# A change to a kernel

A Trainium2 kernel in raw Bass. Each change is traced through the code before it is run; then its result is given, and at the end why.

## The inputs

From the reference program:

~~~python
kernel_name = 'mk_prb_d2_jaxref_r8_95a273'
~~~

The reference program's inputs, by name, type and shape:

~~~text
L0_attn_x: float32 [2, 1024, 256]
L0_attn_W_rvk: float32 [768, 256]
L0_attn_W_out: float32 [256, 256]
L0_attn_time_decay: float32 [256]
L0_attn_time_first: float32 [256]
L0_ffn_Wr: float32 [256, 4]
L0_ffn_br: float32 [4]
L0_ffn_Wg: float32 [4, 256, 1024]
L0_ffn_Wu: float32 [4, 256, 1024]
L0_ffn_Wd: float32 [4, 1024, 256]
L1_attn_block_values: float32 [128, 64, 64, 16]
L1_attn_cols: int32 [128]
L1_attn_rows: int32 [128]
L1_ffn_weight: float32 [256, 256]
L1_ffn_rram_variation: float32 [256, 256]
~~~

## The kernel

This version passes the check below. Parts that the changes do not touch are left out, as marked.

~~~python
from contextlib import ExitStack
import numpy as np
import concourse.bass as bass
from concourse import mybir
F32 = mybir.dt.float32
I32 = mybir.dt.int32
F32R = mybir.dt.float32r
ALU = mybir.AluOpType
ACT = mybir.ActivationFunctionType
AX = mybir.AxisListType
ds = bass.ds
P = 128
BATCH, SEQ, C = 2, 1024, 256
NT = BATCH * SEQ // P
KC = C // P
NE, FF = 4, 1024
KF = FF // P
MT = NT + NE - 1
LOADS = MT + 2
QT = 512
ROUNDS = BATCH * SEQ // QT
NBLK, BS, KS = 128, 64, 16
NROW = SEQ // BS
TAPS = KS // 2
XW = C + KS
SUPERS = 4
MACROS = 2 * SUPERS
BW = KS * BS // 2
MW = 2 * BW
TRASH = MACROS * TAPS * 2
RING = 4
TH_X, TH_W, SC_W = 0.33, 0.2, 0.6
# ... lines 33 to 35 left out
STATE = 5
RP = 6
# ... lines 38 to 40 left out
def build(nc, x, w_rvk, w_out, decay, first, w_r, b_r, w_g, w_u, w_d, blocks, cols, rows, w_t, rram, out):
    x_v = x.rearrange("(i p) c -> p i c", p=P)
    out_v = out.rearrange("(i p) c -> p i c", p=P)
    slots_x = nc.dram_tensor("slots_x", (LOADS * P, C), F32).ap()
    slots_y = nc.dram_tensor("slots_y", (MT * P, C), F32).ap()
    with ExitStack() as ctx:
        place = {}
        def sb(name, shape, dt=F32):
            place[name] = -(-nc.sbuf_base // 32) * 32
            return ctx.enter_context(nc.sbuf_tensor(name, shape, dt))
        def over(name, base, first_col, cols_):
            return nc.alloc_sbuf_tensor_at(name, [P, cols_], F32R, offset=place[base] + 4 * first_col)[:, :]
# ... lines 53 to 58 left out
        assert 2 * per_r == per_e and ROUNDS == 4
        big = sb("big", [P, NE * per_e + per_r + STATE * (QT + 1) + 2 * QT])
        up_at, down_at = KC * FF, 2 * KC * FF
        kvr_loop = big[:, (NE - 1) * per_e:NE * per_e + per_r].rearrange("p (j c a t) -> p j c a t",
                                                                       j=ROUNDS - 1, c=KC, a=3)
        kvr0 = sb("kvr0", [P, 1, KC, 3, QT])
        at = 0
        def part(cols_):
# ... lines 67 to 69 left out
            return big[:, at - cols_:at]
        xc = part(NT * XW).rearrange("p (b i u) -> p b i u", b=BATCH, i=NROW // 2)
        yg_at = at
        yg = part(NT * C).rearrange("p (i c) -> p i c", i=NT)
        tr = sb("tr", [P, KC, NT * P])
        acc_cols = MACROS * MW
        acc = sb("acc", [P, acc_cols + MW])
        x_in = big[:, 0:NT * C].rearrange("p (i c) -> p i c", i=NT)
        xn = big[:, per_e:per_e + NT * C].rearrange("p (i c) -> p i c", i=NT)
        acc_runs = acc[:, :].rearrange("p (g o) -> p g o", o=BS)
        acc_slots = acc[:, 0:acc_cols].rearrange("p (g w) -> p g w", g=MACROS)
        ring = sb("ring", [P, RING, BW])
        w2 = [w.rearrange("p (h j m) -> p h j m", h=2, j=TAPS)
              for w in (kvr0[:, :, :, :, :].rearrange("p a c q t -> p (a c q t)")[:, 0:2 * MW],
                        ring[:, :, :].rearrange("p n w -> p (n w)"), acc[:, 0:2 * MW], acc[:, 2 * MW:4 * MW])]
        spare = part(MW).rearrange("p (h j o) -> p h j o", h=2, j=TAPS)
        halved = part(2 * MW).rearrange("p (h j q o) -> p h j q o", h=2, j=TAPS, q=2)
        wk = big[:, NE * per_e:]
        opq = wk[:, per_r:per_r + STATE * (QT + 1)].rearrange("p (a t) -> p a t", a=STATE)
        o0 = per_r + STATE * (QT + 1)
        b1, b2 = (wk[:, o0 + n * QT:o0 + (n + 1) * QT] for n in range(2))
# ... lines 91 to 98 left out
        th = sb("th", [P, 2, 512])
# ... lines 100 to 105 left out
        wrvk_sb = big[:, w_at:w_at + KC * 3 * C].rearrange("p (k c) -> p k c", k=KC)
        wr_sb = sb("wr_sb", [P, KC, NE])
        br_sb = sb("br_sb", [P, NE])
        dec = sb("dec", [P, KC])
        wv = sb("wv", [P, KC])
        uv = sb("uv", [P, KC])
        carry = sb("carry", [P, KC, ROUNDS + 2, STATE])
# ... lines 113 to 125 stand in the diff
        cols_i = sb("cols_i", [P, NBLK], I32)
        rc_i = sb("rc_i", [P, 2], I32)
        slot_i = sb("slot_i", [P, NBLK], I32)
        spill = sb("spill", [P, NBLK])
        lower = sb("lower", [P, 1])
        rp_i = sb("rp_i", [P, 2], I32)
        cp_i = sb("cp_i", [P, NBLK], I32)
        own_half = sb("own_half", [P, NBLK])
# ... lines 134 to 136 left out
        pos_i = sb("pos_i", [P, NT], I32)
        eid_i = sb("eid_i", [P, LOADS], I32)
        used_i = sb("used_i", [P, 1], I32)
        top_w = sb("top_w", [P, NT])
        stats = sb("stats", [P, NT, 6])
        mv = sb("mv", [P, NT, 2])
        ve = sb("ve", [P, NT])
        eps = sb("eps", [P, 1])
# ... lines 145 to 151 stand in the diff
        e2 = 2 * per_e
        x_hi = over("x_hi", "tr", 0, NT * P * KC).rearrange("p (k n) -> p k n", k=KC)
        x_lo = over("x_lo", "big", e2, NT * P * KC).rearrange("p (k n) -> p k n", k=KC)
        w_hi = over("w_hi", "big", e2 + NT * P * KC, KC * 3 * C).rearrange("p (k c) -> p k c", k=KC)
        w_lo = over("w_lo", "big", w_at, KC * 3 * C).rearrange("p (k c) -> p k c", k=KC)
        wr_2 = over("wr_2", "big", e2 + NT * P * KC + KC * 3 * C, KC * 2 * NE).rearrange("p (k e) -> p k e", k=KC)
        assert NT * P * KC + KC * 3 * C + KC * 2 * NE <= per_e
# ... lines 159 to 174 stand in the diff
        key = b2[:, 128:256]
        odd = key
        same = b2[:, 256:384]
        tmp = b2[:, 384:512]
# ... lines 179 to 184 left out
        keyc, seenc, firstc, fidx, gid, rowf, colf = (sm[:, n:n + 1] for n in range(7))
        pg = [bank("pg0"), bank("pg1")]
        pu = [bank("pu0"), bank("pu1")]
        pt = [bank("pt0"), bank("pt1")]
# ... lines 189 to 195 stand in the diff
        s_x = [sem(f"s_x{n}") for n in range(4)]
        s_c = sem("s_c")
        s_az = sem("s_az")
        s_wr = sem("s_wr")
# ... lines 200 to 203 left out
        s_k = sem("s_k")
# ... lines 205 to 208 left out
        s_w2 = sem("s_w2")
        s_xo = sem("s_xo")
        s_tp = sem("s_tp")
        s_ta = sem("s_ta")
        s_tv = sem("s_tv")
        s_wh = sem("s_wh")
        s_wl = sem("s_wl")
        s_lg = sem("s_lg")
        s_sub = sem("s_sub")
        s_el = sem("s_el")
        s_oh = sem("s_oh")
        s_cn = sem("s_cn")
        s_pi = sem("s_pi")
        s_pos = sem("s_pos")
# ... lines 223 to 270 left out
        s_sd2 = sem("s_sd2")
        s_sm = sem("s_sm")
        s_ws = [sem(f"s_ws{n}") for n in range(SUPERS)]
        s_sp = sem("s_sp")
# ... lines 275 to 287 stand in the diff
            def step(eng, ins):
                ins.then_inc(s, 1)
                count[0] += 1
                eng.wait_ge(s, count[0])
# ... lines 292 to 295 left out
        TAIL = LOOP + ROUND_TILES * (ROUNDS - 1)
        MAYBE = MT - 2
        LATE_LOADS = TAIL + 1
        def rest(eng, tile_, finish):
            used = eng.value_load(used_i[0:1, 0:1], min_val=NT, max_val=MT)
# ... lines 301 to 309 left out
        def skip_counts(eng, pairs_):
            for s_, now, _ in pairs_:
                eng.wait_ge(s_, now)
            for s_, _, more in pairs_:
                eng.sem_inc(s_, more)
        @block.sync
        def _(sp):
            def load_x(n):
# ... lines 318 to 326 stand in the diff
            sp.dma_start(rows_i[:, :], rows.partition_broadcast(P)).then_inc(s_c, 16)
            sp.dma_start(cols_i[:, :], cols.partition_broadcast(P)).then_inc(s_c, 16)
            sp.dma_start(rc_i[:, 0:1], rows.unsqueeze(1)).then_inc(s_c, 16)
            sp.dma_start(rc_i[:, 1:2], cols.unsqueeze(1)).then_inc(s_c, 16)
            sp.wait_ge(s_k, 1)
            sp.dma_start(slots_x.rearrange("(i p) c -> p i c", p=P),
                         zero.unsqueeze(1).to_broadcast([P, LOADS, C])).then_inc(s_zf, 16)
            sp.dma_start(slots_y[MAYBE * P:MT * P, :].rearrange("(i p) c -> p i c", p=P),
                         zero.unsqueeze(1).to_broadcast([P, MT - MAYBE, C])).then_inc(s_zf, 16)
            def load_part(e, part_):
                w = big[:, e * per_e:(e + 1) * per_e]
# ... lines 338 to 341 left out
            def load_chunk(e, part_, q):
                w = big[:, e * per_e:(e + 1) * per_e]
# ... lines 344 to 350 left out
                sp.dma_start(to, from_).then_inc(s_we[e], 16)
            def expert_here(e):
                sp.wait_ge(s_we[e], 16 * (CHUNKS if e else 3))
# ... lines 354 to 361 stand in the diff
            sp.wait_ge(s_sc, 16 * NT)
            sp.dma_start(xs[:, :], slots_x[0:P, :]).then_inc(s_xs, 16)
            full = NBLK // RING
# ... lines 365 to 378 left out
            sp.wait_ge(s_rv, RP * ROUNDS)
# ... lines 380 to 386 left out
            sp.wait_ge(s_wk, UNIT * KC * (ROUNDS - 1))
# ... lines 388 to 416 left out
        def _(g):
            step = stepper(s_k)
            step(g, g.memset(zero, 0.0))
            step(g, g.memset(eps[:, :], EPS))
            step(g, g.memset(ones[:, :], 1.0))
            step(g, g.memset(ident[:, :], 0.0))
            step(g, g.memset(lower[0:64, :], 0.0))
            step(g, g.memset(lower[64:128, :], 1.0))
            step(g, g.affine_select(out=ident[:, :], in_=ident[:, :], compare_op=ALU.not_equal, fill=1.0,
                                    base=0, pattern=[[-1, P]], channel_multiplier=1))
            step(g, g.affine_select(out=before[:, :], in_=ones[:, :], compare_op=ALU.is_gt, fill=0.0,
                                    base=0, pattern=[[1, P]], channel_multiplier=-1))
            step(g, g.affine_select(out=after, in_=ones[:, :], compare_op=ALU.is_gt, fill=0.0,
                                    base=0, pattern=[[-1, P]], channel_multiplier=1))
            step(g, g.iota(iota, pattern=[[1, P]], base=0, channel_multiplier=0,
                           allow_small_or_imprecise_dtypes=True))
            step(g, g.iota(iota_r, pattern=[[-1, P]], base=P, channel_multiplier=0,
                           allow_small_or_imprecise_dtypes=True))
            step(g, g.iota(starts[:, :], pattern=[[P, NT]], base=0, channel_multiplier=0,
# ... lines 436 to 448 stand in the diff
            for i in range(NT):
# ... lines 450 to 456 stand in the diff
                if not first_add:
                    g.wait_ge(s_ba, n)
                a = acc_runs[:, ds(slot, TAPS, 2), :]
                g.tensor_tensor(a, a, ring[:, place, :].rearrange("p (j o) -> p j o", j=TAPS), ALU.add)\
# ... lines 461 to 471 left out
            for i in range(NT):
                if i == 4:
                    g.memset(xc[:, :, :, 0:KS - 1], 0.0).then_inc(s_zz, 1)
                g.indirect_dma_start(out=yg[:, i, :], out_offset=None, in_=slots_y,
                                     in_offset=bass.IndirectOffsetOnAxis(ap=pos_i[:, i:i + 1], axis=0))\
                    .then_inc(s_gy[i // 4], 16)
        @block.scalar
        def _(a):
# ... lines 480 to 486 stand in the diff
                a.activation(ve[:, 4 * m:4 * m + 4], mv[:, 4 * m:4 * m + 4, 1], ACT.Sqrt, bias=eps[:, 0:1])\
                    .then_inc(s_sd, 1)
            def normal(m):
                a.wait_ge(s_rs, m + 1)
                for i in range(4 * m, 4 * m + 4):
                    a.activation(xn[:, i, :], x_in[:, i, :], ACT.Identity, bias=nmr[:, i:i + 1],
# ... lines 493 to 515 stand in the diff
            a.activation(wv[:, :], dec[:, :], ACT.Exp).then_inc(s_cu, 1)
            def piece(j, p, src):
                c, kind = p // 3, p % 3
                a.wait_ge(s_rv, RP * j + p + 1)
                dst = (kvr_loop[:, j - 1] if j else kvr0[:, 0])[:, c, kind, :]
                if kind == 2:
                    a.activation(dst, src[:, :], ACT.Tanh, scale=0.5).then_inc(s_re, 1)
                else:
                    a.activation(dst, src[:, :], ACT.Copy).then_inc(s_re, 1)
            def exps(n, c):
                a.wait_ge(s_wk, UNIT * n + 3)
                a.activation(b2, b1, ACT.Relu).then_inc(s_ex, 1)
                a.activation(b3, b1, ACT.Relu, scale=-1.0).then_inc(s_ex, 1)
# ... lines 529 to 533 left out
            def scaled(n, c):
                a.wait_ge(s_wk, UNIT * n + 6)
                a.activation(fade, opq[:, 3, 1:QT + 1], ACT.Copy, scale=cab[:, 1, c:c + 1]).then_inc(s_ex, 1)
            def load_slot_tile(s):
                a.dma_start(xs[:, :], slots_x[ds(s * P, P), :]).then_inc(s_xs, 16)
            def slot_tile_out(s, par):
                a.wait_ge(s_xt, s + 1)
                a.activation(xs_t[:, par, :, :], py[:, C:C + KC * P].rearrange("p (k n) -> p k n", k=KC), ACT.Copy)\
                    .then_inc(s_xe, 1)
                load_slot_tile(s + 1)
            def half_t(s, f):
                a.wait_ge(s_tr, 2 * s + f + 1)
                a.activation(h_t[:, 4 * f:4 * f + 4, :], pt[0][:, :].rearrange("p (k n) -> p k n", k=4), ACT.Copy)\
                    .then_inc(s_ht, 1)
            def tanh(s, f):
                a.wait_ge(s_gu, 2 * s + f + 1)
                a.activation(th[:, f, :], pg[f][:, :], ACT.Tanh, scale=0.5).then_inc(s_th, 1)
            def y_out(s, par, reuse):
                a.wait_ge(s_y, s + 1)
                a.wait_ge(s_ys[par], reuse + 16)
                a.activation(y_sb[:, par, :], py[:, 0:C], ACT.Copy).then_inc(s_ye, 1)
# ... lines 555 to 571 left out
            for q in range(RP * ROUNDS):
                if q == SOFTMAX_AT:
                    a.wait_ge(s_sub, 1)
                    a.activation(ex, lg, ACT.Exp).then_inc(s_el, 1)
                if q == EXPS_AT:
# ... lines 577 to 582 left out
                piece(q // RP, q % RP, ring_banks[q % 5])
            slot_tile_out(0, 0)
            def all_tiles(unit):
                tile(0, 0, unit((1, 1)), first_tile=True)
                tile(1, 1, late=unit((1, 1)), stored=0)
                with a.Fori(0, ROUNDS - 1) as it:
# ... lines 589 to 593 left out
                for s in range(TAIL, MAYBE):
                    if s == LATE_LOADS:
                        a.wait_ge(s_wk, UNIT * 2 * ROUNDS)
# ... lines 597 to 602 left out
            a.wait_ge(s_pos, 1)
            e9 = a.value_load(eid_i[0:1, E3_TILE:E3_TILE + 1], min_val=0, max_val=NE - 1)
            with a.If(e9 > NE - 2):
                exps(1, 1)
                scaled(1, 1)
                with a.Fori(1, ROUNDS) as j:
# ... lines 609 to 634 left out
            for i in range(NT):
                a.wait_ge(s_qt, i + 1)
                a.activation(xqt_r[:, :, col_of(i):col_of(i) + P],
                             four[i % 2][:, 0:KC * P].rearrange("p (k n) -> p k n", k=KC), ACT.Copy).then_inc(s_qe, 1)
# ... lines 639 to 656 stand in the diff
                w0 = (2 - kind) * C + c * P
                parts = [(w, src, k) for k in range(KC) for w, src in ((w_hi, x_hi), (w_lo, x_hi), (w_hi, x_lo))]
                for n, (w, src, k) in enumerate(parts):
                    mm = t.matmul(dst[:, :], w[:, k, w0:w0 + P], src[:, k, j * QT:(j + 1) * QT],
                                  start=(n == 0), stop=(n == len(parts) - 1))
                mm.then_inc(s_rv, 1)
            def logits(m):
                t.wait_ge(s_ta, 2 * m + 2)
                t.wait_ge(s_tv, 2 * m + 2)
                for i in range(4 * m, 4 * m + 4):
                    for q, (src, k) in enumerate((src, k) for src in (x_hi, x_lo) for k in range(KC)):
                        mm = t.matmul(py[:, 2 * NE * i:2 * NE * i + 2 * NE], src[:, k, col_of(i):col_of(i) + P],
                                      wr_2[:, k, :], start=(q == 0), stop=(q == 2 * KC - 1))
                mm.then_inc(s_lg, 1)
            def pieces(q0, q1):
# ... lines 672 to 708 stand in the diff
                        mm = t.matmul(dst[:, :], xs_t[:, par, k, :],
                                      big[:, ds(e * per_e + (w_at + k * FF + 512 * f), 512)],
                                      start=(k == 0), stop=(k == KC - 1))
                mm.then_inc(s_gu, 1)
            def turn_h(s, f, first_half=False):
# ... lines 714 to 716 left out
                for k in range(4):
                    q = 4 * f + k
                    mm = t.transpose(pt[0][:, k * P:(k + 1) * P], h[:, q * P:(q + 1) * P], ident[:, :])
                mm.then_inc(s_tr, 1)
            def turn_slots(s, py_free=None):
# ... lines 722 to 724 left out
                for k in range(KC):
                    mm = t.transpose(py[:, C + k * P:C + (k + 1) * P], xs[:, k * P:(k + 1) * P], ident[:, :])
                mm.then_inc(s_xt, 1)
            def down(s, after_turn=0):
                e = t.value_load(eid_i[0:1, ds(s, 1)], min_val=0, max_val=NE - 1)
# ... lines 730 to 732 left out
                for k in range(KF):
                    mm = t.matmul(py[:, 0:C], h_t[:, k, :], big[:, ds(e * per_e + (down_at + k * C), C)],
                                  start=(k == 0), stop=(k == KF - 1))
                mm.then_inc(s_y, 1)
            def tile(s, par, first_tile=False, py_free=None):
                e = t.value_load(eid_i[0:1, ds(s, 1)], min_val=0, max_val=NE - 1)
# ... lines 739 to 749 left out
                if first_tile:
                    t.wait_ge(s_re, RP * ROUNDS)
# ... lines 752 to 754 left out
            t.wait_ge(s_pos, 1)
            t.wait_ge(s_cv, 1)
            t.wait_ge(s_re, RP * ROUNDS)
# ... lines 758 to 760 left out
            with t.Fori(0, ROUNDS - 1) as it:
# ... lines 762 to 773 left out
            t.wait_ge(s_wk, UNIT * 2 * ROUNDS)
            def attend(i):
                t.matmul(eight[i // 2][:, C * (i % 2):C * (i % 2) + C], ident[:, :], x1[:, i, :],
                         start=True, stop=False)
                for k in range(KC):
                    mm = t.matmul(eight[i // 2][:, C * (i % 2):C * (i % 2) + C], tr[:, k, col_of(i):col_of(i) + P], wout_sb[:, k, :],
                                  start=False, stop=(k == KC - 1))
                mm.then_inc(s_at, 1)
# ... lines 782 to 787 left out
            def dense(i):
# ... lines 789 to 791 left out
                dst = four[2 + i % 2][:, 0:C]
                parts = [(k, w) for k in range(KC) for w in (wt_hi, wt_lo)]
                for n, (k, w) in enumerate(parts):
                    mm = t.matmul(dst, xqt_r[:, k, col_of(i):col_of(i) + P],
                                  w[:, k, :], start=(n == 0), stop=(n == 2 * KC - 1))
                mm.then_inc(s_f, 1)
            t.wait_ge(s_zz, 1)
            t.wait_ge(s_ba, NBLK)
            for b in range(BATCH):
# ... lines 801 to 803 left out
                for s in range(SUPERS):
                    t.wait_ge(s_ws[s], 64)
                    c = t.value_load(scol_i[0:1, s:s + 1], min_val=0, max_val=NROW // 2 - 1)
                    for tap in range(KS):
                        mm = t.matmul(eight[SUPERS * b + s][:, 0:C], w2[s][:, tap % 2, tap // 2, :],
                                      xc[:, b, ds(c, 1), tap:tap + C].rearrange("p a u -> p (a u)"),
                                      start=(tap == 0), stop=(tap == KS - 1))
                    mm.then_inc(s_z1, 1)
            many = t.value_load(pairs_i[0:1, 0:1], min_val=0, max_val=NBLK)
            with t.If(many > SUPERS):
                t.wait_ge(s_za, 2 * SUPERS)
                t.sem_inc(s_sp, 1)
                with t.Fori(0, NBLK) as n:
                    c = t.value_load(cp_i[0:1, ds(n, 1)], min_val=0, max_val=NROW // 2 - 1)
                    t.wait_ge(s_sm, n * 2 + 2)
                    t.wait_ge(s_sv, n + 1)
                    for tap in range(KS):
                        mm = t.matmul(pt[0][:, :].rearrange("p (b u) -> p b u", b=BATCH),
# ... lines 822 to 824 left out
                    mm.then_inc(s_sp, 1)
            t.wait_ge(s_w1, 1)
            t.wait_ge(s_za, SUPERS)
            for i in range(NT):
                t.wait_ge(s_xq, i // 8 + 1)
# ... lines 830 to 837 stand in the diff
            dense(NT - 1)
        @block.vector
        def _(v):
            step = stepper(s_p)
            def moments(m):
                own = range(4 * m, 4 * m + 4)
                v.wait_ge(s_x[m], 16)
                for i in own:
                    ins = v.bn_stats(stats[:, i, :], x_in[:, i, :])
                step(v, ins)
                for i in own:
                    ins = v.bn_aggr(mv[:, i, :], stats[:, i, :])
                ins.then_inc(s_ve, 1)
            def scales(m):
                own = slice(4 * m, 4 * m + 4)
                v.wait_ge(s_sd, m + 1)
                step(v, v.reciprocal(rstd[:, own], ve[:, own]))
                v.scalar_tensor_tensor(out=nmr[:, own], in0=mv[:, own, 0], scalar=-1.0, in1=rstd[:, own],
                                       op0=ALU.mult, op1=ALU.mult).then_inc(s_rs, 1)
            def low(n):
# ... lines 858 to 893 stand in the diff
            step(v, v.scalar_tensor_tensor(out=key, in0=slot_i[:, :], scalar=float(NROW), in1=cp_i[:, :],
                                           op0=ALU.mult, op1=ALU.add))
            step(v, v.scalar_tensor_tensor(out=keyc, in0=rp_i[:, 0:1], scalar=float(NROW), in1=rp_i[:, 1:2],
                                           op0=ALU.mult, op1=ALU.add))
# ... lines 898 to 931 stand in the diff
            step(v, v.tensor_reduce(seenc, tmp, AX.X, ALU.add))
            step(v, v.tensor_scalar(firstc, seenc, 0.0, None, ALU.is_equal))
            v.tensor_scalar(first_b, ones[:, :], firstc, None, ALU.mult).then_inc(s_fb, 1)
            step(v, v.tensor_tensor(tmp, same, iota_r, ALU.mult))
            step(v, v.tensor_reduce(fidx, tmp, AX.X, ALU.max))
            step(v, v.tensor_scalar(fidx, fidx, -1.0, float(P), ALU.mult, ALU.add))
            step(v, v.tensor_scalar(same, iota, fidx, None, ALU.is_equal))
            v.wait_ge(s_gp, 1)
            step(v, v.tensor_tensor(tmp, same, py[:, 256:384], ALU.mult))
            step(v, v.tensor_reduce(gid, tmp, AX.X, ALU.add))
            step(v, v.tensor_scalar(gid_d, ident[:, :], gid, None, ALU.mult))
            step(v, v.tensor_scalar(row_b, ones[:, :], rowf, None, ALU.mult))
            step(v, v.tensor_scalar(col_b, ones[:, :], colf, None, ALU.mult))
            v.tensor_scalar(sel, iota[:, 0:MACROS], gid, firstc, ALU.is_equal, ALU.mult).then_inc(s_gd, 1)
            v.wait_ge(s_gt, 1)
            step(v, v.scalar_tensor_tensor(out=tmp, in0=py[:, 256:384], scalar=float(4 * TAPS), in1=spill[:, :],
                                           op0=ALU.mult, op1=ALU.add))
            step(v, v.tensor_scalar(slot_i[:, :], tmp, float(TRASH), None, ALU.min))
            step(v, v.tensor_scalar(tmp, odd, lower[:, 0:1], None, ALU.is_equal))
            step(v, v.scalar_tensor_tensor(out=spill[:, :], in0=py[:, 256:384], scalar=float(SUPERS), in1=tmp,
                                           op0=ALU.is_ge, op1=ALU.mult))
            step(v, v.tensor_copy(srow_i[:, :], py[:, 384:384 + MACROS]))
            step(v, v.tensor_copy(scol_i[:, :], py[:, 400:400 + MACROS]))
            v.tensor_copy(pairs_i[:, :], py[:, 416:417]).then_inc(s_cv, 1)
# ... lines 956 to 962 stand in the diff
            step(v, v.tensor_scalar(wv[:, :], wv[:, :], -1.0, None, ALU.mult))
            step(v, v.tensor_tensor(hs[:, 0, :], wv[:, :], uv[:, :], ALU.add))
            v.tensor_scalar(hs[:, 1, :], hs[:, 0, :], 0.0, None, ALU.min).then_inc(s_hs, 1)
            v.wait_ge(s_hs, 1)
            v.tensor_scalar(hs[:, 0, :], hs[:, 0, :], -1.0, 0.0, ALU.mult, ALU.min).then_inc(s_hs, 1)
            def wkv(n, j, c, part_, j_static=False):
                kvr = kvr0 if j_static else kvr_loop
                jr = 0 if j_static else j - 1
                kk, vv, tt = (kvr[:, ds(jr, 1), c, q, :].rearrange("p a t -> p (a t)") for q in range(3))
# ... lines 972 to 975 left out
                w_b = wv[:, c:c + 1].to_broadcast([P, QT])
# ... lines 977 to 980 left out
                pieces = RP * j + 3 * c
                steps = [
                    lambda: v.tensor_copy(opq[:, :, 0:1], carry[:, c, ds(j, 1), :].rearrange("p a q -> p q a")),
                    lambda: scan(o_new, w_b, kk, opq[:, 0, 0:1], ALU.add, ALU.max),
                    lambda: stt(out=b1, in0=o_old, scalar=wv[:, c:c + 1], in1=kk, op0=ALU.add, op1=ALU.subtract),
                    lambda: tt_(add_new, up_new, vv, ALU.mult),
                    lambda: scan(qs_new, up_old, fade, opq[:, 2, 0:1], ALU.add, ALU.mult),
                    lambda: scan(ps_new, add_old, fade, opq[:, 1, 0:1], ALU.add, ALU.mult),
                    lambda: stt(out=b1, in0=qs_new, scalar=ca, in1=gain, op0=ALU.mult, op1=ALU.add),
                    lambda: v.reciprocal(b1, b1),
                    lambda: v.tensor_copy(carry[:, c, ds(j + 2, 1), :].rearrange("p a q -> p q a"),
                                          opq[:, :, QT:QT + 1]),
                    lambda: stt(out=fade, in0=ps_new, scalar=ca, in1=fade, op0=ALU.mult, op1=ALU.add),
                    lambda: stt(out=fade, in0=tt, scalar=1.0, in1=fade, op0=ALU.add, op1=ALU.mult),
                    lambda: stt(out=tr[:, c, ds(j * QT, QT)], in0=fade, scalar=0.5, in1=b1, op0=ALU.mult, op1=ALU.mult),
                ]
                assert len(steps) == UNIT
                waits = {1: [(s_re, pieces + 1)],
                         3: [(s_re, pieces + 2), (s_ex, EXPS * n + 3)],
# ... lines 1000 to 1002 left out
                         10: [(s_re, pieces + 3)],
                         11: [(s_rv, RP * j + RP)]}
# ... lines 1005 to 1009 left out
            def act_half(s, f):
                v.wait_ge(s_th, 2 * s + f + 1)
                v.scalar_tensor_tensor(out=th[:, f, :], in0=th[:, f, :], scalar=1.0, in1=pu[f][:, :],
                                       op0=ALU.add, op1=ALU.mult).then_inc(s_ha, 1)
                v.wait_ge(s_ha, 2 * s + f + 1)
                v.scalar_tensor_tensor(out=h[:, 512 * f:512 * f + 512], in0=pg[f][:, :], scalar=0.5,
                                       in1=th[:, f, :], op0=ALU.mult, op1=ALU.mult).then_inc(s_h, 1)
# ... lines 1017 to 1025 left out
            def all_tiles(unit):
                for s in range(LOOP):
                    tile(s, unit((1, 0, 1)), *PARTS[s], j_static=True)
                with v.Fori(0, ROUNDS - 1) as it:
# ... lines 1030 to 1033 left out
            e9 = v.value_load(eid_i[0:1, E3_TILE:E3_TILE + 1], min_val=0, max_val=NE - 1)
            with v.If(e9 > NE - 2):
                wkv(1, 0, 1, (0, UNIT), j_static=True)
                with v.Fori(1, ROUNDS) as j:
# ... lines 1038 to 1049 left out
            pos_w, neg_w = th[:, 0, :].rearrange("p (k c) -> p k c", k=KC), th[:, 1, :].rearrange("p (k c) -> p k c", k=KC)
            step(v, v.tensor_scalar(pos_w, wt_sb, TH_W, SC_W, ALU.is_gt, ALU.mult))
            step(v, v.tensor_scalar(neg_w, wt_sb, -TH_W, -SC_W, ALU.is_lt, ALU.mult))
            step(v, v.tensor_tensor(pos_w, pos_w, neg_w, ALU.add))
            step(v, v.tensor_tensor(pos_w, pos_w, rr_sb, ALU.add))
            step(v, v.tensor_scalar(wt_hi, pos_w, -0.5, None, ALU.mult))
            v.scalar_tensor_tensor(out=wt_lo, in0=pos_w, scalar=-0.5, in1=wt_hi.bitcast(F32), op0=ALU.mult,
                                   op1=ALU.subtract).then_inc(s_w1, 1)
            v.wait_ge(s_q0, 1)
            def sums_of(m):
# ... lines 1060 to 1062 left out
                for i in own:
                    v.scalar_tensor_tensor(out=x1[:, i, :], in0=yg[:, i, :], scalar=top_w[:, i:i + 1],
                                           in1=eight[i // 2][:, C * (i % 2):C * (i % 2) + C],
                                           op0=ALU.mult, op1=ALU.add).then_inc(s_a1, 1)
                v.wait_ge(s_a1, 4 * m + 4)
                for i in own:
                    ins = v.bn_stats(stats[:, i, :], x1[:, i, :])
                step(v, ins)
                for i in own:
                    ins = v.bn_aggr(mv[:, i, :], stats[:, i, :])
                step(v, ins)
                v.tensor_scalar(ve[:, 4 * m:4 * m + 4], mv[:, 4 * m:4 * m + 4, 1], EPS, None, ALU.add).then_inc(s_v1, 1)
            def normalise(m):
# ... lines 1076 to 1080 left out
                for i in (4 * m, 4 * m + 1):
                    v.tensor_scalar(xc[:, i // 8, i % 8, KS - 1:KS - 1 + C], x1[:, i, :], mv[:, i, 0:1],
                                    rstd[:, i:i + 1], ALU.subtract, ALU.mult).then_inc(s_ln, 1)
            for m in range(4):
                sums_of(m)
                normalise(m)
            v.wait_ge(s_ln, NT // 2)
# ... lines 1088 to 1096 stand in the diff
                for s in range(SUPERS):
                    r = v.value_load(srow_i[0:1, s:s + 1], min_val=0, max_val=NROW // 2 - 1)
                    v.wait_ge(s_z1, b * SUPERS + s + 1)
                    if b or s:
                        v.wait_ge(s_za, b * SUPERS + s)
                    rows_ = x1_rows[:, b, ds(r, 1), :].rearrange("p a c -> p (a c)")
                    v.tensor_tensor(rows_, rows_, eight[SUPERS * b + s][:, 0:C], ALU.add).then_inc(s_za, 1)
# ... lines 1104 to 1108 left out
            with v.If(many > SUPERS):
                v.sem_inc(s_sv, 1)
                with v.Fori(0, NBLK) as n:
                    v.wait_ge(s_sd2, n * 32 + 32)
                    for q in range(2):
                        v.tensor_scalar(halved[:, :, :, q, :], spare[:, :, :, :], own_half[:, ds(n, 1)], None, ALU.mult)\
# ... lines 1115 to 1119 left out
                    v.scalar_tensor_tensor(out=rows_, in0=pt[0][:, :].rearrange("p (b u) -> p b u", b=BATCH),
                                           scalar=spill[:, ds(n, 1)], in1=rows_, op0=ALU.mult, op1=ALU.add)\
                        .then_inc(s_sv, 1)
                v.wait_ge(s_sv, NBLK + 1)
            for i in range(NT):
                v.wait_ge(s_f, i + 1)
                v.tensor_tensor(x1[:, i, :], x1[:, i, :], four[2 + i % 2][:, 0:C], ALU.add).then_inc(s_fa, 1)
def kernel(**inputs):
# ... lines 1128 to 1132 left out
    blk = a["L1_attn_block_values"].reshape(NBLK, BS, BS, TAPS, 2)
# ... lines 1134 to 1158 left out
~~~

## The check

Each version is built for the chip and then run in the instruction-level simulator with its race detector on. The run must end, and the outputs must be finite and agree with the reference within bounds. A version can fail by a data race, a semaphore race, a deadlock, NaN or inf, wrong values, a read of memory that it has not written, or a refusal by the build. The simulator fills memory that was never written with NaN and refuses most reads of bytes that still belong to an earlier tile.

## Change 1, to the kernel above

~~~diff
--- before.py
+++ after.py
@@ -113,13 +113,15 @@
         hs = sb("hs", [P, 2, KC])
         cab = sb("cab", [P, 2, KC])
         ident = sb("ident", [P, P])
-        ident_r = sb("ident_r", [P, P], F32R)
         before = th[:, 0, 0:P]
         after = h[:, 0:P]
         zero = h[:, P:P + C]
         iota = h_t[:, 0, :]
         iota_r = h_t[:, 1, :]
         ones = th[:, 0, P:2 * P]
+        not_before = th[:, 0, 2 * P:3 * P]
+        new_token = th[:, 0, 384:448]
+        new_expert = th[:, 0, 448:512]
         starts = sb("starts", [P, NT])
         tiles = sb("tiles", [P, LOADS])
         rows_i = sb("rows_i", [P, NBLK], I32)
@@ -145,7 +147,7 @@
         root0 = sb("root0", [P, 1])
         rstd = sb("rstd", [P, NT])
         nmr = sb("nmr", [P, NT])
-        xq_r = over("xq_r", "big", yg_at, NT * C).rearrange("p (i c) -> p i c", i=NT)
+        xq = yg
         xqt_r = over("xqt_r", "tr", 0, NT * C).rearrange("p (k n) -> p k n", k=KC)
         wt_hi = over("wt_hi", "big", NE * per_e + o1 + 512, KC * C).rearrange("p (k c) -> p k c", k=KC)
         wt_lo = over("wt_lo", "th", 512, KC * C).rearrange("p (k c) -> p k c", k=KC)
@@ -159,16 +161,15 @@
         lg = b1[:, 0:64].rearrange("p (i e) -> p i e", e=NE)
         mx = b1[:, 64:80]
         oh = b1[:, 80:144].rearrange("p (i e) -> p i e", e=NE)
-        seen = b1[:, 208:224]
-        seen_2 = b1[:, 144:160]
+        hits = b1[:, 144:208]
         ex = b1[:, 224:288].rearrange("p (i e) -> p i e", e=NE)
         sums = b1[:, 288:304]
         incl = b1[:, 304:368].rearrange("p (e i) -> p e i", e=NE)
         cmp = b1[:, 368:432].rearrange("p (e i) -> p e i", e=NE)
-        t_e = b1[:, 432:436]
-        t_end = b1[:, 436:440]
-        t_beg = b1[:, 440:444]
-        ps = b1[:, 444:508].rearrange("p (i e) -> p i e", e=NE)
+        t_e = b1[:, 432:437]
+        t_at = b1[:, 437:442]
+        t_beg, t_end = t_at[:, 0:NE], t_at[:, 1:1 + NE]
+        ps = b1[:, 444:508].rearrange("p (e i) -> p e i", e=NE)
         pos = b2[:, 0:16]
         ecmp = b2[:, 16:16 + 3 * LOADS].rearrange("p (s e) -> p s e", e=3)
         eid = b2[:, 80:80 + LOADS]
@@ -189,7 +190,7 @@
         py = bank("py")
         pr = bank("pr")
         four = [pg[0], pu[0], pg[1], pu[1]]
-        turned = four + [pt[1], pt[0], pr]
+        turned = [pg[0], pt[1], pr]
         ring_banks = [pu[0], pg[1], pu[1], pt[0], pg[0]]
         eight = four + pt + [py, pr]
         fade, gain = pt[1][:, :], pr[:, :]
@@ -275,13 +276,13 @@
         s_sv = sem("s_sv")
         s_o = sem("s_o")
         block = ctx.enter_context(nc.Block())
-        N_CONST = 13
+        N_CONST = 19
         WARM_UP = 12
         E3_TURN = 22
         CHUNKS = 12
-        EXPS_AT = 13
+        EXPS_AT = 19
         SCALED_AT = EXPS_AT + 3
-        SOFTMAX_AT = 3
+        SOFTMAX_AT = 6
         N_SMALL = 7
         def stepper(s):
             count = [0]
@@ -318,9 +319,10 @@
                 sp.dma_start(x_in[:, 4 * n:4 * n + 4, :], x_v[:, 4 * n:4 * n + 4, :]).then_inc(s_x[n], 16)
             load_x(0)
             sp.dma_start(wr_sb[:, :, :], w_r.rearrange("(k p) e -> p k e", p=P)).then_inc(s_rw, 16)
-            for n in range(1, 4):
-                load_x(n)
+            load_x(1)
             sp.dma_start(wrvk_sb[:, :, :], w_rvk.rearrange("(k p) c -> p k c", p=P)).then_inc(s_wr, 16)
+            load_x(2)
+            load_x(3)
             sp.dma_start(br_sb[:, :], b_r.partition_broadcast(P)).then_inc(s_c, 16)
             sp.dma_start(dec[:, :], decay).then_inc(s_c, 16)
             sp.dma_start(uv[:, :], first).then_inc(s_c, 16)
@@ -354,8 +356,6 @@
                 sp.sem_inc(s_wt, 1)
             for n in range(RING):
                 sp.dma_start(ring[:, n, :], blocks[n]).then_inc(s_bk[n], 16)
-            sp.dma_start(acc[:, :].rearrange("p (g c) -> p g c", c=C),
-                         zero.unsqueeze(1).to_broadcast([P, (acc_cols + MW) // C, C])).then_inc(s_az, 16)
             sp.wait_ge(s_xo, NT)
             for q in range(3):
                 load_part(0, q)
@@ -436,13 +436,24 @@
                            allow_small_or_imprecise_dtypes=True))
             step(g, g.iota(tiles[:, :], pattern=[[1, LOADS]], base=0, channel_multiplier=0,
                            allow_small_or_imprecise_dtypes=True))
+            step(g, g.memset(not_before, -1.0))
+            step(g, g.affine_select(out=not_before, in_=not_before, compare_op=ALU.is_ge, fill=0.0,
+                                    base=0, pattern=[[-1, P]], channel_multiplier=1))
+            step(g, g.memset(th[:, 0, 384:512], 1.0))
+            step(g, g.memset(new_token.rearrange("p (i e) -> p i e", e=NE)[:, :, 0:1], 0.0))
+            step(g, g.memset(new_expert.rearrange("p (e i) -> p e i", e=NE)[:, :, 0:1], 0.0))
+            step(g, g.memset(t_e[:, 0:1], 0.0))
             g.wait_ge(s_wh, 1)
             g.tensor_tensor(wr_2[:, :, NE:], wr_sb[:, :, :], wr_2[:, :, 0:NE].bitcast(F32), ALU.subtract)\
                 .then_inc(s_wl, 1)
             g.wait_ge(s_wr, 16)
-            g.tensor_copy(w_hi, wrvk_sb[:, :, :]).then_inc(s_wh, 1)
-            g.wait_ge(s_wh, 2)
-            g.tensor_tensor(w_lo, wrvk_sb[:, :, :], w_hi.bitcast(F32), ALU.subtract).then_inc(s_w2, 1)
+            for c in range(KC):
+                whole, hi, lo = (w.rearrange("p k (d c n) -> p k d c n", d=3, c=KC)[:, :, :, c, :]
+                                 for w in (wrvk_sb, w_hi, w_lo))
+                g.tensor_copy(hi, whole).then_inc(s_wh, 1)
+                g.wait_ge(s_wh, 2 + c)
+                g.tensor_tensor(lo, whole, hi.bitcast(F32), ALU.subtract).then_inc(s_w2, 1)
+            g.memset(acc[:, :], 0.0).then_inc(s_az, 1)
             g.wait_ge(s_pi, 1)
             g.wait_ge(s_xo, NT)
             g.wait_ge(s_zf, 32)
@@ -450,7 +461,7 @@
                 g.indirect_dma_start(out=slots_x, out_offset=bass.IndirectOffsetOnAxis(ap=pos_i[:, i:i + 1], axis=0),
                                      in_=xn[:, i, :], in_offset=None).then_inc(s_sc, 16)
             g.wait_ge(s_cv, 1)
-            g.wait_ge(s_az, 16)
+            g.wait_ge(s_az, 1)
             def add_block(n, place, turn, first_add=False):
                 slot = g.value_load(slot_i[0:1, ds(n, 1)], min_val=0, max_val=TRASH)
                 g.wait_ge(s_bk[place], 16 * turn)
@@ -480,7 +491,7 @@
             def high(n):
                 a.wait_ge(s_tp, n + 1)
                 a.activation(x_hi[:, :, col_of(2 * n):col_of(2 * n) + 2 * P].rearrange("p k (t n) -> p k t n", t=2),
-                             turned[n % 7][:, :].rearrange("p (t k n) -> p k t n", t=2, k=KC), ACT.Copy)\
+                             turned[n % 3][:, :].rearrange("p (t k n) -> p k t n", t=2, k=KC), ACT.Copy)\
                     .then_inc(s_ta, 1)
             def deviation(m):
                 a.wait_ge(s_ve, m + 1)
@@ -493,23 +504,22 @@
                                  scale=rstd[:, i:i + 1]).then_inc(s_xo, 1)
             a.wait_ge(s_k, 2)
             a.activation(root0[:, :], eps[:, :], ACT.Sqrt).then_inc(s_q2, 1)
-            a.wait_ge(s_k, N_CONST)
             deviation(0)
             normal(0)
             a.wait_ge(s_rw, 16)
             a.activation(wr_2[:, :, 0:NE], wr_sb[:, :, :], ACT.Copy).then_inc(s_wh, 1)
+            high(0)
             deviation(1)
-            high(0)
             high(1)
-            deviation(2)
             normal(1)
-            deviation(3)
-            normal(2)
             high(2)
             high(3)
+            deviation(2)
+            normal(2)
+            high(4)
+            deviation(3)
+            high(5)
             normal(3)
-            high(4)
-            high(5)
             high(6)
             high(7)
             a.wait_ge(s_c, 16 * N_SMALL)
@@ -639,18 +649,19 @@
         @block.tensor
         def _(t):
             t.wait_ge(s_k, 7)
-            for n in range(WARM_UP):
-                t.matmul(pr[:, 0:P], ident[:, :], ident[:, :], start=True, stop=True)
-            t.wait_ge(s_k, N_CONST)
+            def stay_warm(n):
+                for _ in range(n):
+                    t.matmul(pr[:, 0:P], ident[:, :], ident[:, :], start=True, stop=True)
+            stay_warm(WARM_UP)
             def turn_pair(n):
                 t.wait_ge(s_xo, 2 * n + 2)
-                if n >= 7:
-                    t.wait_ge(s_ta, n - 6)
-                    t.wait_ge(s_tv, n - 6)
+                if n >= 3:
+                    t.wait_ge(s_ta, n - 2)
+                    t.wait_ge(s_tv, n - 2)
                 for tt in range(2):
                     for k in range(KC):
                         q = (tt * KC + k) * P
-                        mm = t.transpose(turned[n % 7][:, q:q + P], xn[:, 2 * n + tt, k * P:(k + 1) * P], ident[:, :])
+                        mm = t.transpose(turned[n % 3][:, q:q + P], xn[:, 2 * n + tt, k * P:(k + 1) * P], ident[:, :])
                 mm.then_inc(s_tp, 1)
             def piece(j, p, dst):
                 c, kind = p // 3, p % 3
@@ -672,37 +683,45 @@
                 for q in range(q0, q1):
                     if q >= 5:
                         t.wait_ge(s_re, q - 4)
+                    else:
+                        t.wait_ge(s_w2, 1 + q // 3)
+                        t.wait_ge(s_ta, 7 if q == 4 else 2)
+                        t.wait_ge(s_tv, 7 if q == 4 else 2)
                     piece(q // RP, q % RP, ring_banks[q % 5])
-            for n in range(4):
-                turn_pair(n)
+            turn_pair(0)
+            turn_pair(1)
+            stay_warm(8)
+            turn_pair(2)
+            turn_pair(3)
+            pieces(0, 1)
             t.wait_ge(s_wh, 1)
             t.wait_ge(s_wl, 1)
             logits(0)
             turn_pair(4)
             turn_pair(5)
+            pieces(1, 2)
             logits(1)
             turn_pair(6)
             turn_pair(7)
-            t.wait_ge(s_w2, 1)
-            pieces(0, 1)
             logits(2)
-            pieces(1, 2)
+            pieces(2, 3)
             logits(3)
-            pieces(2, 4)
+            pieces(3, 6)
+            t.wait_ge(s_k, N_CONST)
             t.wait_ge(s_oh, 1)
-            t.matmul(py[:, 128:192], before[:, :], oh.rearrange("p i e -> p (i e)"), start=True, stop=True)
-            t.matmul(py[:, 192:256], ones[:, :], oh.rearrange("p i e -> p (i e)"), start=True, stop=True)\
+            t.matmul(py[:, 128:192], not_before, oh.rearrange("p i e -> p e i"), start=True, stop=True)
+            t.matmul(py[:, 192:256], ones[:, :], oh.rearrange("p i e -> p e i"), start=True, stop=True)\
                 .then_inc(s_cn, 1)
-            pieces(4, 8)
+            pieces(6, 11)
             t.wait_ge(s_fb, 1)
             t.matmul(py[:, 256:384], first_b, before[:, :], start=True, stop=True).then_inc(s_gp, 1)
-            pieces(8, 10)
+            pieces(11, 14)
             t.wait_ge(s_gd, 1)
             t.matmul(py[:, 256:384], ones[:, :], gid_d, start=True, stop=True)
             t.matmul(py[:, 384:384 + MACROS], row_b, sel, start=True, stop=True)
             t.matmul(py[:, 400:400 + MACROS], col_b, sel, start=True, stop=True)
             t.matmul(py[:, 416:417], first_b, ones[:, 0:1], start=True, stop=True).then_inc(s_gt, 1)
-            pieces(10, RP * ROUNDS)
+            pieces(14, RP * ROUNDS)
             def gate_up(s, par, f, e):
                 for dst, w_at in ((pg[f], 0), (pu[f], up_at)):
                     for k in range(KC):
@@ -830,8 +849,7 @@
                 if i >= 2:
                     t.wait_ge(s_qe, i - 1)
                 for k in range(KC):
-                    mm = t.matmul(four[i % 2][:, k * P:(k + 1) * P], xq_r[:, i, k * P:(k + 1) * P],
-                                  ident_r[:, :], start=True, stop=True)
+                    mm = t.transpose(four[i % 2][:, k * P:(k + 1) * P], xq[:, i, k * P:(k + 1) * P], ident[:, :])
                 mm.then_inc(s_qt, 1)
                 if i:
                     dense(i - 1)
@@ -858,36 +876,59 @@
                 v.wait_ge(s_ta, n + 1)
                 own = slice(col_of(2 * n), col_of(2 * n) + 2 * P)
                 v.tensor_tensor(x_lo[:, :, own].rearrange("p k (t n) -> p k t n", t=2),
-                                turned[n % 7][:, :].rearrange("p (t k n) -> p k t n", t=2, k=KC),
+                                turned[n % 3][:, :].rearrange("p (t k n) -> p k t n", t=2, k=KC),
                                 x_hi[:, :, own].bitcast(F32).rearrange("p k (t n) -> p k t n", t=2),
                                 ALU.subtract).then_inc(s_tv, 1)
-            v.wait_ge(s_k, N_CONST)
             moments(0)
             scales(0)
             moments(1)
-            moments(2)
             scales(1)
-            moments(3)
-            scales(2)
             low(0)
             low(1)
+            moments(2)
+            low(2)
+            scales(2)
+            low(3)
+            moments(3)
             scales(3)
-            for n in range(2, NT // 2):
+            for n in range(4, NT // 2):
                 low(n)
+            v.wait_ge(s_k, N_CONST)
             v.wait_ge(s_c, 16 * N_SMALL)
             v.wait_ge(s_lg, ROUNDS)
             halves = py[:, 0:128].rearrange("p (i h e) -> p h i e", h=2, e=NE)
+            flat = "p i e -> p (i e)"
             step(v, v.tensor_tensor(lg, halves[:, 0], br_sb[:, :].unsqueeze(1).to_broadcast([P, NT, NE]), ALU.add))
             step(v, v.tensor_tensor(lg, lg, halves[:, 1], ALU.add))
             step(v, v.tensor_reduce(mx, lg, AX.X, ALU.max))
+            step(v, v.tensor_tensor(oh, lg, mx.unsqueeze(2).to_broadcast([P, NT, NE]), ALU.is_ge))
+            step(v, v.tensor_tensor_scan(hits, new_token, oh.rearrange(flat), 0.0, ALU.mult, ALU.add))
+            v.scalar_tensor_tensor(out=oh.rearrange(flat), in0=hits, scalar=1.0, in1=oh.rearrange(flat),
+                                   op0=ALU.is_equal, op1=ALU.mult).then_inc(s_oh, 1)
             v.tensor_tensor(lg, lg, mx.unsqueeze(2).to_broadcast([P, NT, NE]), ALU.subtract).then_inc(s_sub, 1)
-            v.wait_ge(s_sub, 1)
-            step(v, v.tensor_scalar(oh, lg, 0.0, None, ALU.is_ge))
-            step(v, v.tensor_tensor(seen, oh[:, :, 0], oh[:, :, 1], ALU.max))
-            step(v, v.tensor_tensor(seen_2, seen, oh[:, :, 2], ALU.max))
-            step(v, v.tensor_tensor(oh[:, :, 1], oh[:, :, 1], oh[:, :, 0], ALU.is_gt))
-            step(v, v.tensor_tensor(oh[:, :, 2], oh[:, :, 2], seen, ALU.is_gt))
-            v.tensor_tensor(oh[:, :, 3], oh[:, :, 3], seen_2, ALU.is_gt).then_inc(s_oh, 1)
+            v.wait_ge(s_cn, 1)
+            step(v, v.tensor_tensor_scan(incl.rearrange("p e i -> p (e i)"), new_expert, py[:, 192:256], 0.0,
+                                         ALU.mult, ALU.add))
+            v.tensor_tensor(ps.rearrange("p e i -> p (e i)"), incl.rearrange("p e i -> p (e i)"), py[:, 128:192], ALU.add)
+            step(v, v.tensor_tensor(cmp, incl[:, :, NT - 1:NT].to_broadcast([P, NE, NT]),
+                                    starts[:, :].unsqueeze(1).to_broadcast([P, NE, NT]), ALU.is_gt))
+            step(v, v.tensor_reduce(t_e[:, 1:1 + NE], cmp, AX.X, ALU.add))
+            step(v, v.tensor_tensor_scan(t_at, ones[:, 0:1 + NE], t_e, 0.0, ALU.mult, ALU.add))
+            step(v, v.scalar_tensor_tensor(out=ps, in0=t_beg.unsqueeze(2).to_broadcast([P, NE, NT]), scalar=float(P),
+                                           in1=ps, op0=ALU.mult, op1=ALU.add))
+            step(v, v.tensor_tensor(ps, ps, oh.rearrange("p i e -> p e i"), ALU.mult))
+            step(v, v.tensor_reduce(pos, ps.rearrange("p e i -> p i e"), AX.X, ALU.add))
+            v.tensor_copy(pos_i[:, :], pos).then_inc(s_pi, 1)
+            step(v, v.tensor_copy(used_i[:, :], t_end[:, NE - 1:NE]))
+            step(v, v.tensor_tensor(ecmp, tiles[:, :].unsqueeze(2).to_broadcast([P, LOADS, 3]),
+                                    t_end[:, 0:3].unsqueeze(1).to_broadcast([P, LOADS, 3]), ALU.is_ge))
+            step(v, v.tensor_reduce(eid, ecmp, AX.X, ALU.add))
+            v.tensor_copy(eid_i[:, :], eid).then_inc(s_pos, 1)
+            step(v, v.scalar_tensor_tensor(out=tmp, in0=cp_i[:, :], scalar=-2.0, in1=cols_i[:, :],
+                                           op0=ALU.mult, op1=ALU.add))
+            step(v, v.tensor_scalar(own_half[:, :], tmp, lower[:, 0:1], None, ALU.is_equal))
+            step(v, v.scalar_tensor_tensor(out=spill[:, :], in0=tmp, scalar=float(2 * TAPS), in1=odd,
+                                           op0=ALU.mult, op1=ALU.add))
             step(v, v.tensor_scalar(slot_i[:, :], rows_i[:, :], 1, None, ALU.arith_shift_right))
             step(v, v.tensor_scalar(cp_i[:, :], cols_i[:, :], 1, None, ALU.arith_shift_right))
             step(v, v.tensor_scalar(rp_i[:, :], rc_i[:, :], 1, None, ALU.arith_shift_right))
@@ -898,34 +939,6 @@
             step(v, v.tensor_copy(sm[:, 5:7], rp_i[:, :]))
             step(v, v.tensor_scalar(same, key, keyc, None, ALU.is_equal))
             step(v, v.scalar_tensor_tensor(out=odd, in0=slot_i[:, :], scalar=-2.0, in1=rows_i[:, :],
-                                           op0=ALU.mult, op1=ALU.add))
-            v.wait_ge(s_cn, 1)
-            total = py[:, 192:256].rearrange("p (i e) -> p e i", e=NE)
-            for e in range(NE):
-                ins = v.tensor_tensor_scan(incl[:, e, :], ones[:, 0:NT], total[:, e, :], 0.0, ALU.mult, ALU.add)
-            step(v, ins)
-            step(v, v.tensor_tensor(cmp, incl[:, :, NT - 1:NT].to_broadcast([P, NE, NT]),
-                                    starts[:, :].unsqueeze(1).to_broadcast([P, NE, NT]), ALU.is_gt))
-            step(v, v.tensor_reduce(t_e, cmp, AX.X, ALU.add))
-            step(v, v.tensor_tensor_scan(t_end, ones[:, 0:NE], t_e, 0.0, ALU.mult, ALU.add))
-            step(v, v.tensor_tensor(t_beg, t_end, t_e, ALU.subtract))
-            step(v, v.tensor_tensor(ps, incl.rearrange("p e i -> p i e"), py[:, 128:192].rearrange(
-                "p (i e) -> p i e", e=NE), ALU.add))
-            step(v, v.tensor_tensor(ps, ps, py[:, 192:256].rearrange("p (i e) -> p i e", e=NE), ALU.subtract))
-            step(v, v.tensor_scalar(t_beg, t_beg, float(P), None, ALU.mult))
-            step(v, v.tensor_tensor(ps, ps, t_beg.unsqueeze(1).to_broadcast([P, NT, NE]), ALU.add))
-            step(v, v.tensor_tensor(ps, ps, oh, ALU.mult))
-            step(v, v.tensor_reduce(pos, ps, AX.X, ALU.add))
-            v.tensor_copy(pos_i[:, :], pos).then_inc(s_pi, 1)
-            step(v, v.tensor_copy(used_i[:, :], t_end[:, NE - 1:NE]))
-            step(v, v.tensor_tensor(ecmp, tiles[:, :].unsqueeze(2).to_broadcast([P, LOADS, 3]),
-                                    t_end[:, 0:3].unsqueeze(1).to_broadcast([P, LOADS, 3]), ALU.is_ge))
-            step(v, v.tensor_reduce(eid, ecmp, AX.X, ALU.add))
-            v.tensor_copy(eid_i[:, :], eid).then_inc(s_pos, 1)
-            step(v, v.scalar_tensor_tensor(out=tmp, in0=cp_i[:, :], scalar=-2.0, in1=cols_i[:, :],
-                                           op0=ALU.mult, op1=ALU.add))
-            step(v, v.tensor_scalar(own_half[:, :], tmp, lower[:, 0:1], None, ALU.is_equal))
-            step(v, v.scalar_tensor_tensor(out=spill[:, :], in0=tmp, scalar=float(2 * TAPS), in1=odd,
                                            op0=ALU.mult, op1=ALU.add))
             step(v, v.tensor_copy(rows_i[:, :], slot_i[:, :]))
             step(v, v.tensor_tensor(tmp, same, after, ALU.mult))
@@ -956,7 +969,6 @@
             v.wait_ge(s_el, 1)
             step(v, v.tensor_reduce(sums, ex, AX.X, ALU.add))
             step(v, v.reciprocal(top_w[:, :], sums))
-            step(v, v.tensor_copy(ident_r[:, :], ident[:, :]))
             step(v, v.memset(carry[:, :, :, 0:1], -1e38))
             step(v, v.memset(carry[:, :, :, 1:STATE], 0.0))
             v.wait_ge(s_cu, 1)
@@ -1088,9 +1100,9 @@
             def quantise(b):
                 v.wait_ge(s_lo, 4 * b + 4)
                 src = xc[:, b, :, KS - 1:KS - 1 + C]
-                dst = xq_r[:, 8 * b:8 * b + 8, :]
+                dst = xq[:, 8 * b:8 * b + 8, :]
                 step(v, v.tensor_scalar(dst, src, TH_X, None, ALU.is_gt))
-                v.scalar_tensor_tensor(out=dst, in0=src, scalar=-TH_X, in1=dst.bitcast(F32), op0=ALU.is_lt,
+                v.scalar_tensor_tensor(out=dst, in0=src, scalar=-TH_X, in1=dst, op0=ALU.is_lt,
                                        op1=ALU.subtract).then_inc(s_xq, 1)
             quantise(0)
             def conv_sums(b):
~~~

### Trace

**Step 1. The hunks in order.**
- Tiles: `ident_r` goes. `not_before`, `new_token` and `new_expert` appear in `th[:, 0, 256:512]`.
- `xq_r` (F32R alias) becomes `xq = yg`.
- Small views in `b1`: `seen`/`seen_2` become `hits` (144:208), `t_e` is 5 wide, `t_at` is 437:442, and `ps` is in (e i) order.
- `turned` shrinks from 7 banks to `[pg[0], pt[1], pr]`.
- `N_CONST` 19, `EXPS_AT` 19, `SOFTMAX_AT` 6.
- Sync: the `wrvk_sb` load comes earlier, and the DMA that zeroed `acc` is removed.
- GpSimd: six more constants, `w_hi`/`w_lo` split per c, `acc` memset with `s_az` +1, and its wait is now 1.
- Scalar: `turned[n % 3]`, a new order of high/deviation/normal, and the `N_CONST` wait goes.
- Tensor: `stay_warm`, reuse waits at n >= 3, waits for q < 5, new piece ranges, count matmuls in (e i) order, and `t.transpose` of `xq`.
- Vector: new order of moments/scales/low, new router arithmetic, and the expert block moves ahead of the row/column block. The `ident_r` copy goes, and quantise writes `xq`.

**Step 2. Constant count.** Old steps are six memsets, three selects, two iotas, `starts` and `tiles`, which makes 13. The additions are the memset and select of `not_before`, the memset of `th[:, 0, 384:512]`, two strided memsets, and `t_e[:, 0:1]`, giving 19. Tensor and Vector both wait for 19 before using them. Scalar needs only `eps`, written at step 2, and `a.wait_ge(s_k, 2)` still stands.

**Step 3. Does a turned bank get overwritten early?** Pairs 0, 3, 6 use `pg[0]`; 1, 4, 7 use `pt[1]`; 2, 5 use `pr`. At n=3 the waits are `s_ta` 1 and `s_tv` 1, which retire pair 0. At n=7 they are 5 and 5, retiring pair 4. `stay_warm(8)` writes `pr` before pair 2, while pairs 0 and 1 sit in other banks. Nothing collides.

**Step 4. Pieces against pairs.** `ring_banks` for q=0..3 are `pu[0]`, `pg[1]`, `pu[1]`, `pt[0]`, none of them in `turned`. q=4 takes `pg[0]` and waits for 7 on both `s_ta` and `s_tv`, so pair 6 is retired. Weights: q=0..2 wait `s_w2` 1, and q=3,4 wait 2. q=5 relies on the earlier wait for 2. q=6 is j=1, and `logits(3)` has already waited `s_ta` 8 and `s_tv` 8. These orders hold.

**Step 5. Deadlock?** Vector increments `s_oh` and then `s_sub`, both from the logits. Scalar waits `s_sub` before its piece 6, so `s_re` reaches 6 first. `pieces(6, 11)` needs at most `s_re` 6 at q=10, by which time Scalar has passed pieces 0 to 5. `pieces(11, 14)` needs 9, and Scalar's next stop is q=19. Vector's `s_gd` depends on `s_gp`, issued after `pieces(6, 11)`. No cycle shows. Bodies at `EXPS_AT` are partly left out.

**Step 6. Weights and `acc`.** For c=0 the copy raises `s_wh` to 2 and the wait is 2+0; for c=1 it reaches 3 and the wait is 3. The Tensor wait `s_wh` 1 belongs to Scalar's `wr_2` copy, and GpSimd itself waits 1 before its own increments, so only that copy can meet it. The `acc` memset raises `s_az` to 1 and the wait is 1. GpSimd writing SBUF is legal.

**Step 7. Router arithmetic.** `not_before[p, n]` is -1 where p >= n. Its matmul therefore gives minus the count from n onward, and adding the inclusive total leaves the tiles before plus the rows before: the old exclusive count. `new_token` zeros restart `hits` at every token, and `hits == 1` times `oh` keeps the first maximum. `t_at` scans `[0, t_e...]`, so `t_beg` is columns 0:4 and `t_end` 1:5. The `ps` add has no increment, but three steps lie between it and its reader, and Vector is strict FIFO with those steps waited on. Views in `b1`: 144:208, 432:437, 437:442 and 444:508 stay disjoint.

**Step 8. PSUM reads of `py`.** Vector reads 128:256 after `s_cn`. Tensor's next write to `py` waits `s_fb`, which Vector raises later. The bank stays ordered.

**Step 9. Final transposes.** `xq` is F32, and `ident` and the bank are F32. The quantise pair writes `dst`, waits through `step`, and reads it back. `s_xq` still guards the turn. Legal.

**Step 10. The moved expert block.** What follows `eid_i` in the new text, with its operands?
- `tmp = cp_i * -2 + cols_i`
- `own_half = (tmp == lower)`
- `spill = tmp * 16 + odd`
- only then `slot_i = rows_i >> 1`, `cp_i = cols_i >> 1`, `rp_i = rc_i >> 1`
- then `key`, `keyc`, `same`, and `odd = slot_i * -2 + rows_i`.

The old order wrote `cp_i` and `odd` first and formed `tmp`, `own_half` and `spill` afterwards. The removed run in the last hunk takes away that later copy, so the three instructions remain only in the early place.

**Step 11. Does anything write `cp_i` before the early read?** `cp_i = sb("cp_i", [P, NBLK], I32)` is its own allocation. The sync loads fill `rows_i`, `cols_i` and `rc_i`, not `cp_i`. GpSimd's 19 constants do not touch it. Its only printed write is the `arith_shift_right` that now comes three instructions later on the same in-order queue. The bytes are unwritten at the read.

**Step 12. And `odd`?** `odd = key = b2[:, 128:256]`. Before this point `b2` receives `pos` (0:16), `ecmp` (16:79), `eid` (80:101) and `tmp` (384:512). Columns 128:256 are first written by `key`, later. The `spill` read is therefore a second unwritten read, here of F32 fill. The fault is on every schedule because each instruction is stepped in program order.

**Step 13. Downstream.** `spill` feeds `slot_i` and `own_half` feeds the halving of blocks, so values would also be wrong or NaN. Those effects come after the read itself.

**Step 14. Weighing.** Banks, counts, semaphores and router arithmetic trace clean. The certain fault is the read of `cp_i` before its first write, followed by `odd`. The forecast is a refusal for reading memory never written.

Verdict before the run: it reads memory that it has not written, or goes out of bounds (chance of passing: 3 in 100).

### Result

The version read memory that it had not written, or went out of bounds.

~~~text
RuntimeError: Attempt to read data for sbuf tensor cp_i (id: 35) accessed memory that's uninitialized
~~~

## Trying a fix

Steps 10 to 12 already found it: the message's `cp_i` is the `in0` of the early `tmp` instruction, ahead of its `arith_shift_right`, and `odd` is read early by `spill`. The three moved instructions must follow the writes of `cp_i` and `odd`; the expert block can stay early.

~~~diff
--- before.py
+++ after.py
@@ -925,9 +925,4 @@
             step(v, v.tensor_reduce(eid, ecmp, AX.X, ALU.add))
             v.tensor_copy(eid_i[:, :], eid).then_inc(s_pos, 1)
-            step(v, v.scalar_tensor_tensor(out=tmp, in0=cp_i[:, :], scalar=-2.0, in1=cols_i[:, :],
-                                           op0=ALU.mult, op1=ALU.add))
-            step(v, v.tensor_scalar(own_half[:, :], tmp, lower[:, 0:1], None, ALU.is_equal))
-            step(v, v.scalar_tensor_tensor(out=spill[:, :], in0=tmp, scalar=float(2 * TAPS), in1=odd,
-                                           op0=ALU.mult, op1=ALU.add))
             step(v, v.tensor_scalar(slot_i[:, :], rows_i[:, :], 1, None, ALU.arith_shift_right))
             step(v, v.tensor_scalar(cp_i[:, :], cols_i[:, :], 1, None, ALU.arith_shift_right))
@@ -940,4 +935,9 @@
             step(v, v.tensor_scalar(same, key, keyc, None, ALU.is_equal))
             step(v, v.scalar_tensor_tensor(out=odd, in0=slot_i[:, :], scalar=-2.0, in1=rows_i[:, :],
+                                           op0=ALU.mult, op1=ALU.add))
+            step(v, v.scalar_tensor_tensor(out=tmp, in0=cp_i[:, :], scalar=-2.0, in1=cols_i[:, :],
+                                           op0=ALU.mult, op1=ALU.add))
+            step(v, v.tensor_scalar(own_half[:, :], tmp, lower[:, 0:1], None, ALU.is_equal))
+            step(v, v.scalar_tensor_tensor(out=spill[:, :], in0=tmp, scalar=float(2 * TAPS), in1=odd,
                                            op0=ALU.mult, op1=ALU.add))
             step(v, v.tensor_copy(rows_i[:, :], slot_i[:, :]))
~~~

`cp_i` and `odd` are now written and waited for before their reads, and `rows_i` is overwritten only afterwards. `tmp` is free there, and every moved instruction keeps its `step`, so the count in `s_p` is unchanged. The expert block uses `b2` only below column 101 and needs nothing from the block after it. What remains is a fault the first one hid, such as a race in a left-out line; the traced banks, waits and router arithmetic make that less likely. Chance of passing: 86 in 100.

The patched version passed the check.

The run confirms that the reordered lines build, stay free of races and leave the outputs right; the patched version was not run on a chip. The patch cures the fault and adds no wait. It gives up only the early place of three instructions, while the expert block stays ahead of the row and column block. No run tested the change's other hunks alone.

## Why change 1 failed

The check refuses a read of memory that the version has not written, and that rule, stated under "The check", decides the case. In the passing kernel these lines were protected by order and by waits: the shift into `cp_i` and the instruction that forms `odd` stood before them, each followed by its `step` wait.

A chip would be harmed too. `own_half` and `spill` would be formed from whatever bytes SBUF held. `own_half` is not formed again, and `spill` goes into `slot_i` before it is formed anew from `py` and `tmp`, so blocks could be added into wrong slots. The code settles this; no chip run was made.

The trace in hindsight. The forecast before the run was right, by the right cause. Steps 10 and 11 decided it, by listing the order of the moved block and searching for a write of `cp_i`.

Step 11 has one wrong count: "now comes three instructions later". After the `tmp` read come `own_half`, `spill`, `slot_i` and then the `cp_i` shift, so it is four later. Step 10 also misplaces the removed run: it is in the hunk `@@ -898,34 +939,6 @@`, not in the last hunk, which changes `quantise`.

Step 12 names a second unwritten read, of `odd`. The failing run stopped at `cp_i`, so that read was never reached, and part of the layout of `b2` is left out. The patched version does not have it, since `odd` is written just before. Step 5 rested partly on left-out bodies. The patched version's pass shows no deadlock or race in the simulator for the other changes of steps 2 to 9, taken together.

To carry over. When a block of instructions is moved up a queue, list each operand of every moved line and find the write whose value it needs. A line must stay behind the writes whose values it reads, or those writes must move up with it.
